# A change to a kernel

A Trainium2 kernel in raw Bass for eight cores. Each change is traced through the code before it is run; then its result is given, and at the end why.

## The inputs

From the reference program:

~~~python
kernel_name = 'mk_recurrent_d2_jaxref_r8_a1a90c'
~~~

The reference program's inputs, by name, type and shape, before any split over the cores:

~~~text
L0_attn_x: float32 [4, 1024, 128]
L0_attn_g1: float32 [128]
L0_attn_b1: float32 [128]
L0_attn_Wqkv_a: float32 [128, 384]
L0_attn_bqkv_a: float32 [384]
L0_attn_Wp_a: float32 [128, 128]
L0_attn_bp_a: float32 [128]
L0_attn_Wqkv_s: float32 [128, 384]
L0_attn_bqkv_s: float32 [384]
L0_attn_Wo_s: float32 [128, 128]
L0_attn_bo_s: float32 [128]
L0_attn_Wo: float32 [128, 128]
L0_attn_bo: float32 [128]
L0_attn_gm: float32 [128]
L0_attn_bm: float32 [128]
L0_attn_W1: float32 [128, 512]
L0_attn_b1m: float32 [512]
L0_attn_W2: float32 [512, 128]
L0_attn_b2m: float32 [128]
L0_ffn_W_fc: float32 [512, 128]
L0_ffn_ln_w: float32 [512]
L0_ffn_ln_b: float32 [512]
L0_ffn_W_proj: float32 [128, 512]
L1_attn_wq: float32 [1024, 128]
L1_attn_wk: float32 [1024, 128]
L1_attn_wv: float32 [1024, 128]
L1_attn_wo: float32 [128, 1024]
L1_ffn_w_gate: float32 [352, 128]
L1_ffn_w_up: float32 [352, 128]
L1_ffn_w_down: float32 [128, 352]
~~~

## The kernel

This version passes the check below. Parts that the changes do not touch are left out, as marked.

~~~python
from contextlib import ExitStack
import numpy as np
import concourse.bass as bass
from concourse import mybir
F32 = mybir.dt.float32
F32R = mybir.dt.float32r
BF16 = mybir.dt.bfloat16
I32 = mybir.dt.int32
ALU = mybir.AluOpType
ACT = mybir.ActivationFunctionType
X = mybir.AxisListType.X
NB, L, C = 1, 1024, 128
NCORES, NSEQ = 8, 4
P = 128
T = L // P
H0, E0 = 16, 8
GH = 4
# ... lines 18 to 20 left out
FI = 352
QB = 16
# ... lines 23 to 52 left out
    def __init__(self, sem, per_seq, before=0):
        self.sem, self.per_seq, self.before = sem, per_seq, before
    def __call__(self, b, count):
        return self.sem, b * self.per_seq + (self.before + count)
TQ = T // 2
SLOTS = (3, 2, 1, 0)
WIDTH = [2 * P * (j + 1) for j in range(TQ)]
P_AT = [sum(WIDTH[:j]) for j in range(TQ)]
GROUPS = (((4, 2), (5, 2)), ((6, 3), (2, 1)), ((7, 3), (3, 1)), ((0, 0),), ((1, 0),))
NG = len(GROUPS)
NPT = 3
# ... lines 64 to 90 stand in the diff
def program(nc, x, head_w, wv_t, wo_t, wtab, vtab, rtab, ctab, w_gate, w_up, w_down, out):
    with ExitStack() as ctx:
        def sb(name, shape, dt=F32):
            return ctx.enter_context(nc.sbuf_tensor(name, shape, dt))
        def sem(name):
            return ctx.enter_context(nc.semaphore(name))
        def sig(name, per_seq, before=0):
# ... lines 98 to 101 left out
        ident = cst[:, C_ID:C_ID + P]
# ... lines 103 to 117 left out
        half = sb("half", [P, 4])
        wgT = sb("wgT", [P, 2, FI])
        xs = sb("xs", [P, T, C])
        xn = sb("xn", [P, T, C])
        xa = sb("xa", [P, T, C])
        tmp = sb("tmp", [P, T, C])
# ... lines 124 to 127 left out
        wdT = xaT[:, TQ * P:TQ * P + 3 * P].rearrange("p (k n) -> p k n", k=3)
# ... lines 129 to 131 left out
        gate = sb("gate", [P, T, C])
# ... lines 133 to 149 left out
        wo = sb("wo", [P, NPAIR, C])
# ... lines 151 to 157 left out
        with ExitStack() as layer0:
            def sb0(name, shape, dt=F32):
                return layer0.enter_context(nc.sbuf_tensor(name, shape, dt))
# ... lines 161 to 178 left out
        if True:
            def sb1(name, shape, dt=F32):
                return ctx.enter_context(nc.sbuf_tensor(name, shape, dt))
            kT_hi, kT_lo = ([sb1(f"kT_{part}{k}", [P, L], F32R) for k in range(2)] for part in ("hi", "lo"))
            qT_hi, qT_lo = ([sb1(f"qT_{part}{k}", [P, TQ * P], F32R) for k in range(2)] for part in ("hi", "lo"))
            vall = [sb1(f"vall{k}", [P, T, 2, 4 * E1]) for k in range(2)]
            wqkT = sb1("wqkT", [P, 2, NPAIR, P])
            pb_more = [sb1(f"pb{k}", [P, 2560]) for k in range(2)]
# ... lines 187 to 199 stand in the diff
        x1q = s0[:, 0:TQ, :]
        pair = [ctx.enter_context(nc.psum_tensor(f"pair{i}", [P, 2, 512], F32)) for i in range(4)]
        def flat(k):
            return pair[k][:, :, :].rearrange("p a n -> p (a n)")
# ... lines 204 to 209 left out
        def bank(n):
            return pair[n // 2][:, n % 2, :]
# ... lines 212 to 261 left out
        g_ready = sem("g_ready")
        s_full = sem("scores_filled")
        s_max = sem("scores_max")
        s_exp = sem("scores_exp")
# ... lines 266 to 277 stand in the diff
        k_full = sem("k_filled")
        k_hi = sem("k_hi_ready")
        k_lo = sem("k_lo_ready")
# ... lines 281 to 283 left out
        x_full = sem("ffn_filled")
        x_by_a = sem("ffn_drained_by_scalar")
        x_by_v = sem("ffn_drained_by_vector")
# ... lines 287 to 295 left out
        ready = sem("result_ready")
        block = ctx.enter_context(nc.Block())
        def drained(eng, b, name):
            k = JOB[name]
            eng.wait_ge(*(by_v if JOBS[k][1] == "v" else by_a)(b, drained_count(k)))
        def scores_of(j, h):
# ... lines 302 to 318 stand in the diff
                return x_by_v, int(n[1]) + 1
            return x_by_a, X_BY_A.index(n) + 1
        def v_ready(eng, p):
# ... lines 322 to 325 left out
        def _(sp):
            sp.dma_start(xs[:, :, :], x.rearrange("(t p) c -> p t c", p=P)).then_inc(x_in.sem, 16)
# ... lines 328 to 333 left out
            for k in range(2):
                sp.dma_start(wo[k * E1:(k + 1) * E1, :, :], wo_t[:, k * NPAIR:(k + 1) * NPAIR, :]).then_inc(hw_in, 16)
            sp.wait_ge(xb_ready.sem, 1)
            drained(sp, 0, "xnT")
            for k, w in enumerate((w_gate, w_up)):
                sp.dma_start(wnat[:, k, 0:2, :], w[0:2 * P, :].rearrange("(t p) c -> p t c", p=P)).then_inc(wstage_in, 16)
                sp.dma_start(wnat[0:FI - 2 * P, k, 2, :], w[2 * P:FI, :]).then_inc(wstage_in, 16)
            sp.dma_start(xn[:, 6:8, :].rearrange("p t c -> p (t c)"), w_down[:, 0:2 * P]).then_inc(wstage_in, 16)
            sp.dma_start(wdn_rest[:, :], w_down[:, 2 * P:FI]).then_inc(wstage_in, 16)
            sp.wait_ge(ready, 1)
            sp.dma_start(out.rearrange("(t p) c -> p t c", p=P), xdq).then_inc(stored.sem, 16)
            sp.wait_ge(*stored(0, 16))
        @block.gpsimd
        def _(pool):
# ... lines 348 to 351 left out
            def rstd(b, k, dst, src):
                pool.wait_ge(*stat_in(b, k + 1))
                pool.tensor_tensor(dst, src, mhalf[:, :], ALU.pow).then_inc(rstd_out.sem, 1)
# ... lines 355 to 359 left out
            for k, w in enumerate((W_FC, W_PROJ)):
                m = wts[:, w:w + FF]
                above, below = ((linT, sumT)[k][:, n * FF:(n + 1) * FF] for n in range(2))
                pool.tensor_scalar(above, m, half[:, k:k + 1], None, ALU.is_gt).then_inc(tern_own, 1)
                pool.tensor_scalar(below, m, half[:, 2 + k:3 + k], None, ALU.is_lt).then_inc(tern_own, 1)
                pool.wait_ge(tern_own, 2 * (k + 1))
                pool.tensor_tensor(m, above, below, ALU.subtract).then_inc(tern_ready, 1)
            for b in range(NB):
# ... lines 368 to 371 left out
                def link(ins):
                    step(ins)
                    pool.wait_ge(*p_own(b, steps[0]))
# ... lines 375 to 378 left out
                pool.tensor_tensor(xa[:, :, :], xn[:, :, :], row[:, R_BO:R_BO + C].unsqueeze(1)
                                   .broadcast_to([P, T, C]), ALU.add).then_inc(xb_ready.sem, 1)
# ... lines 381 to 442 left out
                for n in range(FP4_STEPS):
                    if n == 3:
                        rstd(b, 3, st[:, 3, :], st[:, 2, :])
                    if n == 10:
                        rstd(b, 4, st[:, 3, :], st[:, 2, :])
                        pool.wait_ge(*xn_ready(b, 4))
                        own_blocks(xnq, xn).then_inc(xnq_ready, 1)
                        pool.wait_ge(xnq_ready, 1)
                    fp4_step(0, n)
                own_blocks(x1q, x1).then_inc(x1q_ready, 1)
# ... lines 453 to 456 left out
        def _(act):
# ... lines 458 to 463 left out
            for dst, src, n in ((ident_b, C_ID, P), (causal_b, C_CAUS, 2 * P)):
                act.activation(dst[:, :], cst[:, src:src + n], ACT.Copy).then_inc(set_a, 1)
# ... lines 466 to 470 left out
            for b in range(NB):
# ... lines 472 to 537 left out
                act.activation(gate[:, :, :], jtiles("ffn"), ACT.Silu).then_inc(by_a.sem, 1)
# ... lines 539 to 545 left out
                for n, at in enumerate((2, 3, 6, 7)):
                    act.wait_ge(g_full, n + 1)
                    act.activation(wqkT[:, n // 2, 4 * (n % 2):4 * (n % 2) + 4, :].rearrange("p h c -> p (h c)"), bank(at),
                                   ACT.Copy).then_inc(g_ready, 1)
# ... lines 550 to 556 stand in the diff
                    act.wait_ge(q_full, i + 1)
                    act.activation(qT_hi[i % 2][:, :], ring_bank("q", i), ACT.Copy, scale=L1_SCALE).then_inc(q_hi, 1)
                def exp(i, n, h):
                    j = SLOTS[n]
                    act.wait_ge(s_max, (i * TQ + n) * 2 + h + 1)
                    act.activation(pb[2 * (i % 2) + h][:, P_AT[j]:P_AT[j] + WIDTH[j]], scores_of(j, h), ACT.Exp,
# ... lines 563 to 569 stand in the diff
                def v_part(m):
                    act.wait_ge(v_full, m + 1)
                    act.activation(vall[m // T][:, m % T, :, :].rearrange("p h e -> p (h e)"), ring_bank("v", m), ACT.Copy)\
                       .then_inc(v_by_a, 1)
                def rdenT_part(p):
                    act.wait_ge(r_full, p + 1)
                    if p:
                        act.wait_ge(o_ready, p)
                    act.activation(rdT, ring_bank("rd", p), ACT.Copy).then_inc(rT_ready, 1)
                def fp4_parts(part):
                    act.wait_ge(fp4_done, part)
                    if part == 1:
                        src, size = xnq.rearrange("p t n -> p (t n)"), TQ * C
                        act.wait_ge(xnq_ready, 1)
                    else:
                        src, size = hh[:, (part - 2) * 2:(part - 1) * 2, :].rearrange("p t n -> p (t n)"), HALF
                        act.wait_ge(x_by_v, 2 * (part - 1))
                    act.activation(fa[:, 0:size], src, ACT.Abs).then_inc(fp4_abs, 1)
                    act.activation(fs[:, 0:size], src, ACT.Sign).then_inc(fp4_abs, 1)
                def ffn_part(name):
                    if name[0] == "u":
                        return
                    src = ring_bank("x", name)
                    act.wait_ge(x_full, X_JOBS.index(name) + 1)
                    if name == "xqT":
                        act.activation(xaT[:, 0:TQ * P], src, ACT.Copy).then_inc(x_by_a, 1)
                    elif name[0] == "w":
                        k = int(name[1])
                        n = min(P, FI - k * P)
# ... lines 599 to 604 stand in the diff
                        act.activation(sg[:, int(name[1]) % 2, :], src[:, 0:FI], ACT.Silu).then_inc(x_by_a, 1)
                    else:
                        k = int(name[3])
                        n = min(P, FI - k * P)
                        act.activation(hqT[k][0:n, :], src[0:n, :], ACT.Copy).then_inc(x_by_a, 1)
# ... lines 610 to 658 stand in the diff
                    for name in X_AT.get(i, ()):
                        ffn_part(name)
                    if i == 3:
# ... lines 662 to 670 stand in the diff
            def bc(ap, n):
                return ap.unsqueeze(2).broadcast_to([P, ap.shape[1], n])
            def bcm(ap, n):
# ... lines 674 to 678 left out
            def center_step(link, src, step):
                if step == 0:
                    link(dve.tensor_reduce(st[:, 0, :], src, X, ALU.add))
# ... lines 682 to 695 left out
            def fp4_scales(link, part, *srcs):
                at = part * (WN // QB)
                first = at
                for src in srcs:
                    n = src.shape[1] * src.shape[2] // QB
                    link(dve.tensor_reduce(qsc[:, 0, at:at + n], src.rearrange("p t (n q) -> p (t n) q", q=QB), X,
                                           ALU.max, apply_absolute_value=True))
                    at += n
                sc, rs = qsc[:, 0, first:at], qsc[:, 1, first:at]
                link(dve.tensor_scalar(sc, sc, 1.0 / 6.0, 1e-12, ALU.mult, ALU.max))
                link(dve.reciprocal(rs, sc))
                dve.tensor_scalar(sc, sc, 0.5, None, ALU.mult).then_inc(fp4_scale, 1)
            def scale_xn(link, b):
                dve.wait_ge(*rstd_out(b, 1))
                dve.tensor_tensor(xn[:, :, :], xc[:, :, :], bc(st[:, 3, :], C), ALU.mult).then_inc(xn_ready.sem, 1)
                link(dve.tensor_tensor(st[:, 1, :], st[:, 3, :], st[:, 3, :], ALU.mult))
                link(dve.scalar_tensor_tensor(st[:, 7, :], st[:, 6, :], 1.0 / C, st[:, 1, :], ALU.mult, ALU.mult))
                dve.tensor_scalar(st[:, 4, :], st[:, 7, :], LN_EPS, None, ALU.add).then_inc(stat_in.sem, 1)
            def scale_xa(b):
                dve.wait_ge(*rstd_out(b, 2))
                dve.wait_ge(*xn_ready(b, 1))
                dve.tensor_tensor(xa[:, :, :], xn[:, :, :], bc(st[:, 5, :], C), ALU.mult).then_inc(xn_ready.sem, 1)
# ... lines 718 to 729 left out
            dve.tensor_tensor(bsum[:, :], vec[:, V_BPA:V_BPA + 1], vec[:, V_BOS:V_BOS + 1], ALU.add).then_inc(set_v, 1)
# ... lines 731 to 736 left out
            for b in range(NB):
                own[0] = 0
                def link(ins):
                    own[0] += 1
                    ins.then_inc(v_own, 1)
                    dve.wait_ge(v_own, setup_steps + own[0])
# ... lines 743 to 760 left out
                for k in range(2):
                    full(f"v{k}")
                    dve.tensor_tensor(val[:, 4 * k:4 * k + 4, :],
                                      jflat(f"v{k}").rearrange("p (t n) -> p t n", n=2 * C),
                                      bcm(row[:, R_BV:R_BV + 2 * C], 4), ALU.add).then_inc(by_v.sem, 1)
# ... lines 766 to 812 left out
                def win_extract(n):
                    dve.wait_ge(*win_pv(b, 4 * n + 4))
                    dve.tensor_reduce(winT[:, n * P:(n + 1) * P], pick(n), X, ALU.add).then_inc(win_out.sem, 1)
# ... lines 816 to 831 left out
                def lin_extract(n):
                    at = slice(n * P, (n + 1) * P)
                    dve.wait_ge(*lin_pv(b, 4 * n + 4))
                    link(dve.tensor_reduce(red[:, :], pick(n), X, ALU.add))
                    src = red
                    if n:
                        link(dve.tensor_tensor(red2[:, :], red[:, :], interT[:, at], ALU.add))
                        src = red2
                    dve.tensor_tensor(linT[:, at], src[:, :], rdenT[:, at], ALU.mult).then_inc(lin_out.sem, 1)
                full("den")
                dve.tensor_scalar(z1[:, :], jflat("den"), 1e-6, None, ALU.add).then_inc(by_v.sem, 1)
                for s in range(4 * T + 4):
# ... lines 844 to 847 left out
                    if s % 4 == 1 and s // 4 < T:
                        at = slice(s // 4 * P, (s // 4 + 1) * P)
# ... lines 850 to 852 left out
                        dve.reciprocal(rdenT[:, at], z1[:, at]).then_inc(v_own, 1)
# ... lines 854 to 868 left out
                    if 28 <= s < 28 + T:
                        t = s - 28
                        dve.tensor_scalar(hid[:, t, :], hid[:, t, :], hst[:, 1, t:t + 1], hst[:, 4, t:t + 1],
                                          ALU.add, ALU.mult).then_inc(hid_norm.sem, 1)
                full("mixed")
                dve.wait_ge(*xb_ready(b, 1))
                dve.tensor_tensor(s0[:, :, :], jtiles("mixed"), xa[:, :, :], ALU.add).then_inc(by_v.sem, 1)
# ... lines 876 to 878 left out
                link(dve.tensor_tensor(s0[:, :, :], s0[:, :, :], bcm(row[:, R_B2:R_B2 + C], T), ALU.add))
                drained(dve, b, "ffn")
                link(dve.tensor_tensor(tmp[:, :, :], s0[:, :, :], gate[:, :, :], ALU.mult))
                link(dve.tensor_tensor(s0[:, :, :], tmp[:, :, :], xs[:, :, :], ALU.add))
                full("mlp")
                dve.tensor_tensor(tmp[:, :, :], jtiles("mlp"), gate[:, :, :], ALU.mult).then_inc(by_v.sem, 1)
                drained(dve, b, "mlp")
                link(dve.tensor_tensor(x1[:, :, :], tmp[:, :, :], s0[:, :, :], ALU.add))
                center(link, b, 4, x1[:, :, :])
                dve.tensor_tensor(xn[:, :, :], xc[:, :, :], bc(st[:, 3, :], C), ALU.mult).then_inc(xn_ready.sem, 1)
                dve.wait_ge(*xn_ready(b, 4))
# ... lines 890 to 896 stand in the diff
                def q_lo_part(i):
                    dve.wait_ge(q_hi, i + 1)
                    dve.scalar_tensor_tensor(qT_lo[i % 2][:, :], ring_bank("q", i), L1_SCALE, qT_hi[i % 2][:, :],
                                             ALU.mult, ALU.subtract).then_inc(q_lo, 1)
                def row_max(i, n, h):
                    j = SLOTS[n]
                    dve.wait_ge(s_full, (i * TQ + n) * 2 + h + 1)
                    dve.tensor_reduce(nm1[:, i % 2, h, j:j + 1], scores_of(j, h), X, ALU.max, negate=True).then_inc(s_max, 1)
                def row_rden(p):
                    dve.wait_ge(s_exp, (p + 1) * 2 * TQ)
                    if p == 0:
                        dve.wait_ge(x1q_ready, 1)
                    link(dve.reciprocal(rd1[:, :, :], dn1[:, p % 2, :, :]))
                    dve.tensor_copy(rd_wide, rd1[:, :, :].rearrange("p h j -> p j h").unsqueeze(3)
# ... lines 911 to 926 stand in the diff
                       .then_inc(v_by_v, 1)
                def ffn_part(name):
                    if name[0] == "u":
                        t = int(name[1])
                        dve.wait_ge(x_full, X_JOBS.index(name) + 1)
                        dve.wait_ge(x_by_a, X_BY_A.index(f"g{t}") + 1)
                        dve.tensor_tensor(hh[:, t, :], ring_bank("x", name)[:, 0:FI], sg[:, t % 2, :], ALU.mult)\
                           .then_inc(x_by_v, 1)
# ... lines 935 to 996 stand in the diff
                return pe.matmul(o, lhsT, rhs, start=start, stop=stop, **kw)
            pe.wait_ge(cst_in, 16)
            pe.wait_ge(pool_const, 3)
            pe.wait_ge(abs_sums, 2)
            mm(bank(7)[:, 0:2], ones[:, :], rsum[:, :]).then_inc(set_pe, 1)
            for b in range(NB):
# ... lines 1003 to 1029 left out
                for k in range(2):
                    begin(f"v{k}")
                    for t in range(4 * k, 4 * k + 4):
                        for a, w in enumerate((W_QKVA, W_QKVS)):
                            at = (t % 4) * 2 * C + a * C
# ... lines 1035 to 1050 left out
                for s in range(4 * T + 5):
# ... lines 1052 to 1055 left out
                    if s < 4 * T:
                        n, g = s // 4, s % 4
                        rows, j0 = slice(64 * (g // 2), 64 * (g // 2) + 64), GH * (g % 2)
# ... lines 1059 to 1101 left out
                for n in range(T + 1):
# ... lines 1103 to 1110 left out
                    for t in range(2 * n, min(2 * n + 2, T)):
# ... lines 1112 to 1117 left out
                        mm(bank(4 + t % 2), xnT[:, t * P:(t + 1) * P], wfc).then_inc(fc_full.sem, 1)
# ... lines 1119 to 1131 left out
                for a in range(2):
                    at = slice(a * 512, (a + 1) * 512)
# ... lines 1134 to 1165 left out
                for t in range(T):
                    for f in range(FB):
                        ins = mm(jtiles("mlp")[:, t, :], h1T[:, f, t * P:(t + 1) * P],
# ... lines 1169 to 1171 left out
                for n, at in enumerate((2, 3, 6, 7)):
                    for k in range(4):
                        at_p = 4 * (n % 2) + k
                        ins = pe.transpose(bank(at)[:, k * P:(k + 1) * P], hw[:, at_p, n // 2, :], ident)
                    ins.then_inc(g_full, 1)
                pe.wait_ge(*xn_ready(b, 4))
                pe.wait_ge(g_ready, 4)
# ... lines 1179 to 1188 stand in the diff
                def proj_q(i):
                    mm(take("q", i), wqkT[:, 0, i, :], xqT).then_inc(q_full, 1)
                def scores(i, *slots):
                    k = i % 2
                    for n in slots:
                        j = SLOTS[n]
                        if n == 0:
                            pe.wait_ge(k_lo, 2 * i + 2)
                            pe.wait_ge(q_lo, i + 1)
                            if i:
                                pe.wait_ge(s_exp, i * 2 * TQ)
                        else:
                            pe.wait_ge(s_exp, i * 2 * TQ + 2 * min(n, 2))
                        w = WIDTH[j]
                        y = slice(j * P, (j + 1) * P)
                        for at in range(0, w, 512):
                            to = min(w, at + 512)
                            for m, (q_part, k_part) in enumerate(((qT_hi, kT_hi), (qT_hi, kT_lo), (qT_lo, kT_hi))):
                                for h in range(2):
                                    rows = slice(E1 * h, E1 * h + E1)
                                    mm(scores_of(j, h)[:, at:to], q_part[k][rows, y], k_part[k][rows, at:to],
                                       start=(m == 0), stop=(m == 2), skip_group_check=True)
                        for h in range(2):
                            mm(scores_of(j, h)[:, w - 2 * P:w], ident_b[:, :], causal_b[:, :], start=False,
                               skip_group_check=True).then_inc(s_full, 1)
                def project_v(m):
                    o = take("v", m)
                    w = wv[:, :].rearrange("p (k h e) -> p k h e", k=2, e=E1)[:, :, 4 * (m // T):4 * (m // T) + 4, :]
                    t = m % T
                    for k in range(2):
# ... lines 1219 to 1235 stand in the diff
                    for j in range(TQ):
                        ins = pe.transpose(o[:, j * P:(j + 1) * P],
                                           rd_wide[:, j, :, :].rearrange("p h e -> p (h e)"), ident)
# ... lines 1239 to 1246 stand in the diff
                            pe.wait_ge(o_ready, p)
                    at = 0
                    for k, (kb, j0) in enumerate(GROUPS[g]):
                        to = at + (TQ - j0) * P
                        for h in range(2):
                            ins = mm(bank(6)[E1 * h:E1 * h + E1, j0 * P:TQ * P],
                                     vall[p // 4][:, kb, h, (p % 4) * E1:(p % 4) * E1 + E1], pt[n % NPT][h][:, at:to],
# ... lines 1254 to 1270 stand in the diff
                    elif name[0] == "w":
                        k = int(name[1])
                        n = min(P, FI - k * P)
                        pe.wait_ge(fp4_done, 1)
                        for a in range(2):
                            pe.transpose(o[:, a * P:(a + 1) * P], wdq[:, (3 * a + k) * P:(3 * a + k + 1) * P], ident)
                        ins = pe.transpose(o[0:n, 2 * P:3 * P], wdq[:, 6 * P + k * P:6 * P + k * P + n], ident)
                    elif name[0] in "gu":
                        t = int(name[1])
                        if name == "g0":
                            pe.wait_ge(x_by_a, X_BY_A.index("xqT") + 1)
                        ins = mm(o[:, 0:FI], xaT[:, t * P:(t + 1) * P], wgT[:, "gu".index(name[0]), :])
                    else:
# ... lines 1284 to 1286 left out
                        for t in range(TQ):
                            ins = pe.transpose(o[0:n, t * P:(t + 1) * P], hh[:, t, k * P:k * P + n], ident)
                    ins.then_inc(x_full, 1)
                drained(pe, b, "x1T")
                proj_k(0, 0)
                proj_k(0, 1)
                for j in range(TQ):
                    for k in range(2):
                        ins = mm(bank(6)[:, j * P:(j + 1) * P], xn[:, 2 * j + k, :], sel[k], start=(k == 0), stop=(k == 1))
                ins.then_inc(xq_full, 1)
# ... lines 1297 to 1353 stand in the diff
    a = {k.removeprefix("L"): np.asarray(v) for k, v in inputs.items()}
    qk = np.stack([a["1_attn_wq"].reshape(H1, E1, C), a["1_attn_wk"].reshape(H1, E1, C)], axis=1)
    hw = qk.reshape(2, H1 // 2, 2, E1, C).transpose(0, 3, 1, 2, 4).reshape(P, H1 // 2, 2, C)
# ... lines 1357 to 1393 left out
~~~

## The check

Each version is built for the chip and then run in the instruction-level simulator with its race detector on. The run must end, and the outputs must be finite and agree with the reference within bounds. A version can fail by a data race, a semaphore race, a deadlock, NaN or inf, wrong values, a read of memory that it has not written, or a refusal by the build. The simulator fills memory that was never written with NaN and refuses most reads of bytes that still belong to an earlier tile. The race detector takes semaphore waits and drains, with what follows from them, as order. Queue order serves between TensorE's matmuls and transposes, except in the row-tile case below; on another engine it does not order a compute instruction's write after an earlier compute instruction's read, whatever the distance. It also counts as data races, when nothing orders them, two engines on one PSUM bank and 32-partition quadrant, reads included; two matmuls from different row tiles of one tiling mode into one bank and quadrant; and two Pool instructions in which different Q7 cores both read or both write the same 16 partitions, the cores being counted from each operand's start partition. A wait on an engine's compute instruction covers its earlier compute instructions. Most reads of SBUF or PSUM bytes last written under another tensor's name are refused, padding included.

## Change 1, to the kernel above

~~~diff
--- before.py
+++ after.py
@@ -64,27 +64,36 @@
 NPAIR = H1 // 2
 PW = 2 * E1
 V_ALL, V_AHEAD = 2 * T, T
-X_AT = {1: ("w0", "w1"), 2: ("w2", "xqT"), 3: ("g0", "u0", "g1", "u1"), 4: ("g2", "u2", "g3", "u3"),
-        6: ("hqT0",), 7: ("hqT1", "hqT2")}
-X_JOBS = [name for names in X_AT.values() for name in names] + ["down"]
+X_AT = {1: ("w0", "w1", "w2"), 2: ("xqT",), 3: ("g0", "u0", "g1", "u1", "g2", "u2", "g3", "u3"),
+        7: ("hqT0", "hqT1", "hqT2"), 8: ("down",)}
+X_JOBS = [name for names in X_AT.values() for name in names]
 X_BY_A = [name for name in X_JOBS if name[0] != "u"]
 def v_tiles_of(i):
     return range(V_AHEAD + 2 * (i - 1), V_AHEAD + 2 * i) if 1 <= i <= (V_ALL - V_AHEAD) // 2 else range(0)
 def ring_order():
     uses = [("k", 0, 0), ("k", 0, 1), ("q", 0)]
-    for i in range(NPAIR + 1):
-        heads = lambda *groups: [("t", i - 1, g, h) for g in groups for h in range(2)]
-        more = i + 1 < NPAIR
-        uses += heads(0, 1, 2) if i else [("v", m) for m in range(3)]
-        uses += [("k", i + 1, a) for a in range(2)] if more else []
-        uses += heads(3) if i else [("v", m) for m in range(3, 5)]
-        uses += [("q", i + 1)] if more else []
-        uses += heads(4) + [("rd", i - 1)] if i else [("v", m) for m in range(5, V_AHEAD)]
+    for i in range(NPAIR + 2):
+        p, r, more = i - 1, i - 2, i + 1 < NPAIR
+        pair = 0 <= p < NPAIR
+        uses += [("rd", r), ("t", r, 3, 0)] if r >= 0 else []
+        uses += [("t", p, 0, 0)] if pair else []
+        uses += [("k", i + 1, 1)] if more else []
+        uses += [("out", 1)] if r == NPAIR - 1 else []
+        uses += [("t", p, 1, 0), ("t", p, 1, 1)] if pair else []
+        uses += [("v", m) for m in range(4)] if i == 0 else []
+        uses += [("out", 0)] if r == NPAIR // 2 - 1 else []
+        uses += [("t", p, 2, 0), ("t", p, 2, 1)] if pair else []
+        uses += [("q", i + 1), ("k", i + 1, 0)] if more else []
+        uses += [("t", p, 0, 1)] if pair else []
+        uses += [("v", m) for m in range(4, V_AHEAD)] if i == 0 else []
+        uses += [("t", p, 4, 1), ("t", p, 4, 0), ("t", p, 3, 1)] if pair else []
         uses += [("v", m) for m in v_tiles_of(i)]
         uses += [("x", name) for name in X_AT.get(i, ())]
-    return uses + [("x", "down")]
+    return uses
 RING = ring_order()
 RING_AT = {use: at for at, use in enumerate(RING)}
+RING_BANKS = (4, 5, 7)
+T_ORDER = ((0, 1, 2, 4, 3), (1, 2, 0, 4, 3))
 HALF = TQ // 2 * FI
 WN = 2 * 3 * P + FI
 FP4_STEPS = 18
@@ -187,13 +196,17 @@
             fa, fs, fy, fz0, fz1 = (sb1(f"fp4_{k}", [P, WN]) for k in "asyzw")
             hh = sb1("hh", [P, TQ, FI])
             wdq = hh[:, :, :].rearrange("p t n -> p (t n)")[:, 0:WN]
-        hqT = [w.rearrange("p t c -> p (t c)") for w in (xs[:, 0:TQ, :], xs[:, TQ:T, :], xn[:, 0:TQ, :])]
+        v_flat = vall[0][:, :, :, :].rearrange("p t h e -> p (t h e)")
+        hqT = [v_flat[:, k * 512:(k + 1) * 512] for k in range(3)]
+        acc = v_flat[:, 3 * 512:4 * 512].rearrange("p (t c) -> p t c", t=TQ)
+        resid = v_flat[:, 4 * 512:5 * 512].rearrange("p (t c) -> p t c", t=TQ)
         pb = [probs[:, k * 2560:(k + 1) * 2560] for k in range(2)] + [w[:, :] for w in pb_more]
         spare = [probs[:, 5120 + k * 512:5120 + (k + 1) * 512] for k in range(2)]
         tail = [w[:, TQ:T, :].rearrange("p t c -> p (t c)") for w in (gate, s0)]
         pt = [spare, [sumT[:, k * 512:(k + 1) * 512] for k in range(2)], tail]
         hw_flat = hw[:, :, :, :].rearrange("p h k c -> p (h k c)")
-        oT = [hw_flat[:, k * 512:(k + 1) * 512] for k in range(2)]
+        oT = [hw_flat[:, k * 512:(k + 1) * 512] for k in range(2)] \
+            + [w.rearrange("p t c -> p (t c)") for w in (xs[:, 0:TQ, :], xs[:, TQ:T, :])]
         rdT, xqT = (hw_flat[:, k * 512:(k + 1) * 512] for k in range(2, 4))
         xnq = xa[:, TQ:T, :]
         xdq = xa[:, 0:TQ, :]
@@ -266,12 +279,13 @@
         r_ready = sem("rden_ready")
         r_full = sem("rden_transposed")
         rT_ready = sem("rdenT_ready")
-        t_full = sem("probs_transposed")
+        t_full = (sem("probs_transposed_a"), sem("probs_transposed_b"))
         t_a = sem("probsT_by_scalar")
         t_b = sem("probsT_by_vector")
         pv_done = sem("pv_done")
         o_ready = sem("head_out_ready")
-        o_done = sem("out_projected")
+        out_full = sem("out_projected")
+        out_half = sem("out_first_half")
         v_full = sem("v_filled")
         v_by_a = sem("v_by_scalar")
         v_by_v = sem("v_by_vector")
@@ -302,17 +316,23 @@
             at = 512 if j == 0 else 0
             return flat(h)[:, at:at + WIDTH[j]]
         def ring_bank(*use):
-            return bank(4 + RING_AT[use] % 2)
+            return bank(RING_BANKS[RING_AT[use] % 3])
+        def k_count(i, a):
+            return 2 * i + 1 + (a if i == 0 else 1 - a)
+        def t_count(p, g, h):
+            return p * NG + T_ORDER[h].index(g) + 1
         def ring_released(use):
             kind, n = use[0], use[1]
             if kind == "t":
-                return (t_a, t_b)[use[3]], n * NG + use[2] + 1
+                return (t_a, t_b)[use[3]], t_count(*use[1:])
             if kind == "k":
-                return k_lo, 2 * n + use[2] + 1
+                return k_lo, k_count(n, use[2])
             if kind == "q":
                 return q_lo, n + 1
             if kind == "rd":
                 return rT_ready, n + 1
+            if kind == "out":
+                return out_half, 1
             if kind == "v":
                 return (v_by_a, v_by_v)[n % 2], n // 2 + 1
             if n[0] == "u":
@@ -550,7 +570,7 @@
                 act.wait_ge(xq_full, 1)
                 act.activation(xqT, bank(6), ACT.Copy).then_inc(xq_ready, 1)
                 def k_hi_part(i, a):
-                    act.wait_ge(k_full, 2 * i + a + 1)
+                    act.wait_ge(k_full, k_count(i, a))
                     act.activation(kT_hi[i % 2][:, a * 512:(a + 1) * 512], ring_bank("k", i, a), ACT.Copy)\
                        .then_inc(k_hi, 1)
                 def q_hi_part(i):
@@ -563,7 +583,7 @@
                                    bias=nm1[:, i % 2, h, j:j + 1], accum_out=dn1[:, i % 2, h, j:j + 1]).then_inc(s_exp, 1)
                 def pt_part(p, g):
                     n = p * NG + g
-                    act.wait_ge(t_full, 2 * n + 1)
+                    act.wait_ge(t_full[0], t_count(p, g, 0))
                     if n >= NPT:
                         act.wait_ge(pv_done, n - NPT + 1)
                     act.activation(pt[n % NPT][0], ring_bank("t", p, g, 0), ACT.Copy).then_inc(t_a, 1)
@@ -599,6 +619,8 @@
                         for a in range(2):
                             act.activation(wgT[:, a, k * P:k * P + n], src[:, a * P:a * P + n], ACT.Copy)
                         act.activation(wdT[0:n, k, :], src[0:n, 2 * P:3 * P], ACT.Copy).then_inc(x_by_a, 1)
+                    elif name == "down":
+                        act.activation(gate[:, 0:TQ, :], src.rearrange("p (t c) -> p t c", t=TQ), ACT.Silu).then_inc(x_by_a, 1)
                     elif name[0] == "g":
                         if name == "g0":
                             act.wait_ge(x1q_ready, 1)
@@ -610,49 +632,44 @@
                 k_hi_part(0, 0)
                 k_hi_part(0, 1)
                 q_hi_part(0)
-                for i in range(NPAIR + 1):
-                    p, now, more = i - 1, i < NPAIR, i + 1 < NPAIR
-                    if i:
+                for i in range(NPAIR + 2):
+                    p, r, now, more = i - 1, i - 2, i < NPAIR, i + 1 < NPAIR
+                    behind = 0 <= p < NPAIR
+                    if r >= 0:
+                        rdenT_part(r)
+                        pt_part(r, 3)
+                    if behind:
                         pt_part(p, 0)
+                    if more:
+                        k_hi_part(i + 1, 1)
                     if now:
                         exp(i, 0, 0)
-                    if i:
+                        exp(i, 0, 1)
+                    if behind:
                         pt_part(p, 1)
-                    else:
+                    if i == 0:
                         v_part(0)
-                    if now:
-                        exp(i, 0, 1)
-                    if i:
+                        v_part(2)
+                    if i == 1:
+                        fp4_parts(1)
+                    if behind:
                         pt_part(p, 2)
-                    else:
-                        v_part(2)
-                    if i == 2:
-                        fp4_parts(1)
                     if now:
                         exp(i, 1, 0)
-                    if more:
-                        k_hi_part(i + 1, 0)
-                    if now:
                         exp(i, 1, 1)
                     if more:
-                        k_hi_part(i + 1, 1)
-                    if i:
-                        pt_part(p, 3)
-                    else:
+                        q_hi_part(i + 1)
+                        k_hi_part(i + 1, 0)
+                    if i == 0:
                         v_part(4)
+                        v_part(6)
                     if now:
                         exp(i, 2, 0)
                         exp(i, 2, 1)
-                    if more:
-                        q_hi_part(i + 1)
-                    if now:
                         exp(i, 3, 0)
                         exp(i, 3, 1)
-                    if i:
+                    if behind:
                         pt_part(p, 4)
-                        rdenT_part(p)
-                    else:
-                        v_part(6)
                     for m in v_tiles_of(i):
                         if m % 2 == 0:
                             v_part(m)
@@ -662,9 +679,6 @@
                         fp4_parts(2)
                     if i == 5:
                         fp4_parts(3)
-                act.wait_ge(x_full, len(X_JOBS))
-                act.activation(gate[:, 0:TQ, :], ring_bank("x", "down").rearrange("p (t c) -> p t c", t=TQ), ACT.Silu)\
-                   .then_inc(x_by_a, 1)
         @block.vector
         def _(dve):
             own = [0]
@@ -890,7 +904,7 @@
                 full("x1T")
                 dve.tensor_copy(xnT[:, :], jflat("x1T")).then_inc(by_v.sem, 1)
                 def k_lo_part(i, a):
-                    dve.wait_ge(k_hi, 2 * i + a + 1)
+                    dve.wait_ge(k_hi, k_count(i, a))
                     at = slice(a * 512, (a + 1) * 512)
                     dve.tensor_tensor(kT_lo[i % 2][:, at], ring_bank("k", i, a), kT_hi[i % 2][:, at], ALU.subtract)\
                        .then_inc(k_lo, 1)
@@ -911,16 +925,16 @@
                                     .broadcast_to([P, TQ, 2, E1])).then_inc(r_ready, 1)
                 def pt_part(p, g):
                     n = p * NG + g
-                    dve.wait_ge(t_full, 2 * n + 2)
+                    dve.wait_ge(t_full[1], t_count(p, g, 1))
                     if n >= NPT:
                         dve.wait_ge(pv_done, n - NPT + 1)
                     dve.tensor_copy(pt[n % NPT][1], ring_bank("t", p, g, 1)).then_inc(t_b, 1)
                 def out_part(p):
                     dve.wait_ge(rT_ready, p + 1)
                     dve.wait_ge(pv_done, (p + 1) * NG)
-                    if p >= 2:
-                        dve.wait_ge(o_done, p - 1)
-                    dve.tensor_tensor(oT[p % 2], bank(6), rdT, ALU.mult).then_inc(o_ready, 1)
+                    if p == NPAIR // 2:
+                        dve.wait_ge(out_half, 1)
+                    dve.tensor_tensor(oT[p % 4], bank(6), rdT, ALU.mult).then_inc(o_ready, 1)
                 def v_part(m):
                     dve.wait_ge(v_full, m + 1)
                     dve.tensor_copy(vall[m // T][:, m % T, :, :].rearrange("p h e -> p (h e)"), ring_bank("v", m))\
@@ -935,62 +949,67 @@
                 k_lo_part(0, 0)
                 k_lo_part(0, 1)
                 q_lo_part(0)
-                for i in range(NPAIR + 1):
-                    p, now, more = i - 1, i < NPAIR, i + 1 < NPAIR
+                for i in range(NPAIR + 2):
+                    p, r, now, more = i - 1, i - 2, i < NPAIR, i + 1 < NPAIR
+                    behind = 0 <= p < NPAIR
                     if now:
                         row_max(i, 0, 0)
-                    if i:
-                        pt_part(p, 0)
-                    else:
+                        row_max(i, 0, 1)
+                    if more:
+                        k_lo_part(i + 1, 1)
+                    if r >= 0:
+                        out_part(r)
+                    if behind:
+                        pt_part(p, 1)
+                    if i == 0:
                         v_part(1)
-                    if now:
-                        row_max(i, 0, 1)
-                    if i:
-                        pt_part(p, 1)
-                        pt_part(p, 2)
-                        row_rden(p)
+                        v_part(3)
+                    if r == NPAIR // 2 - 1:
+                        dve.wait_ge(out_full, 1)
+                        dve.tensor_copy(acc, ring_bank("out", 0).rearrange("p (t c) -> p t c", t=TQ)).then_inc(out_half, 1)
                     if now:
                         row_max(i, 1, 0)
+                        row_max(i, 1, 1)
+                    if behind:
+                        pt_part(p, 2)
+                        pt_part(p, 0)
                     if more:
-                        k_lo_part(i + 1, 0)
-                    if now:
-                        row_max(i, 1, 1)
-                    if more:
-                        k_lo_part(i + 1, 1)
-                    if i:
-                        pt_part(p, 3)
-                    else:
-                        v_part(3)
+                        q_lo_part(i + 1)
                     if now:
                         row_max(i, 2, 0)
                         row_max(i, 2, 1)
                     if more:
-                        q_lo_part(i + 1)
+                        k_lo_part(i + 1, 0)
                     if now:
                         row_max(i, 3, 0)
                         row_max(i, 3, 1)
-                    if i:
-                        pt_part(p, 4)
-                        out_part(p)
-                    else:
+                    if i == 0:
                         v_part(5)
                         v_part(7)
                         dve.wait_ge(xnq_ready, 1)
                         fp4_scales(link, 1, xnq)
+                    if behind:
+                        pt_part(p, 4)
+                        pt_part(p, 3)
+                        row_rden(p)
                     for m in v_tiles_of(i):
                         if m % 2:
                             v_part(m)
                     for name in X_AT.get(i, ()):
                         ffn_part(name)
-                    if i in (3, 4):
-                        dve.wait_ge(x_by_v, 2 * (i - 2))
-                        fp4_scales(link, i - 1, hh[:, 2 * (i - 3):2 * (i - 2), :])
+                    if i == 3:
+                        for k in range(2):
+                            dve.wait_ge(x_by_v, 2 * (k + 1))
+                            fp4_scales(link, 2 + k, hh[:, 2 * k:2 * k + 2, :])
                 dve.wait_ge(x_by_a, len(X_BY_A))
-                dve.wait_ge(o_done, NPAIR)
+                dve.wait_ge(out_half, 1)
                 dve.wait_ge(x1q_ready, 1)
-                acc = bank(7).rearrange("p (t c) -> p t c", t=TQ)
                 link(dve.tensor_tensor(tmp[:, 0:TQ, :], acc, gate[:, 0:TQ, :], ALU.mult))
-                dve.tensor_tensor(xdq, tmp[:, 0:TQ, :], x1q, ALU.add).then_inc(ready, 1)
+                link(dve.tensor_tensor(resid, tmp[:, 0:TQ, :], x1q, ALU.add))
+                dve.wait_ge(out_full, 2)
+                last = ring_bank("out", 1).rearrange("p (t c) -> p t c", t=TQ)
+                link(dve.tensor_tensor(tmp[:, 0:TQ, :], last, gate[:, 0:TQ, :], ALU.mult))
+                dve.tensor_tensor(xdq, tmp[:, 0:TQ, :], resid, ALU.add).then_inc(ready, 1)
         @block.tensor
         def _(pe):
             def mm(o, lhsT, rhs, start=True, stop=True, **kw):
@@ -1179,10 +1198,11 @@
                 transpose_tiles("x1T", xn)
                 def take(*use):
                     at = RING_AT[use]
-                    if at < 2:
+                    if at < 3:
                         drained(pe, b, "x1T")
+                        pe.wait_ge(g_ready, 4)
                     else:
-                        pe.wait_ge(*ring_released(RING[at - 2]))
+                        pe.wait_ge(*ring_released(RING[at - 3]))
                     return ring_bank(*use)
                 def proj_k(i, a):
                     mm(take("k", i, a), wqkT[:, 1, i, :], xnT[:, a * 512:(a + 1) * 512]).then_inc(k_full, 1)
@@ -1219,17 +1239,16 @@
                         ins = mm(o[:, k * 256:(k + 1) * 256], xnT[:, t * P:(t + 1) * P],
                                  w[:, k, :, :].rearrange("p h e -> p (h e)"))
                     ins.then_inc(v_full, 1)
-                def transposes(p, g):
+                def transposes(p, g, h):
+                    o = take("t", p, g, h)
                     pe.wait_ge(s_exp, 2 * (p * TQ + (TQ - min(j for _, j in GROUPS[g]))))
-                    for h in range(2):
-                        o = take("t", p, g, h)
-                        at = 0
-                        for kb, j0 in GROUPS[g]:
-                            for j in range(j0, TQ):
-                                ins = pe.transpose(o[:, at:at + P],
-                                                   pb[2 * (p % 2) + h][:, P_AT[j] + kb * P:P_AT[j] + (kb + 1) * P], ident)
-                                at += P
-                        ins.then_inc(t_full, 1)
+                    at = 0
+                    for kb, j0 in GROUPS[g]:
+                        for j in range(j0, TQ):
+                            ins = pe.transpose(o[:, at:at + P],
+                                               pb[2 * (p % 2) + h][:, P_AT[j] + kb * P:P_AT[j] + (kb + 1) * P], ident)
+                            at += P
+                    ins.then_inc(t_full[h], 1)
                 def transpose_rden(p):
                     o = take("rd", p)
                     pe.wait_ge(r_ready, p + 1)
@@ -1239,8 +1258,8 @@
                     ins.then_inc(r_full, 1)
                 def pv(p, g):
                     n = p * NG + g
-                    pe.wait_ge(t_a, n + 1)
-                    pe.wait_ge(t_b, n + 1)
+                    pe.wait_ge(t_a, t_count(p, g, 0))
+                    pe.wait_ge(t_b, t_count(p, g, 1))
                     if g == 0:
                         v_ready(pe, p)
                         if p:
@@ -1254,17 +1273,25 @@
                                      start=(g == 0 and k == 0), skip_group_check=True)
                         at = to
                     ins.then_inc(pv_done, 1)
-                def project_out(p):
-                    pe.wait_ge(o_ready, p + 1)
-                    for t in range(TQ):
-                        ins = mm(bank(7)[:, t * C:(t + 1) * C], oT[p % 2][:, t * P:(t + 1) * P], wo[:, p, :],
-                                 start=(p == 0 and t == 0), skip_group_check=True)
-                    ins.then_inc(o_done, 1)
+                def project_out(half, *pairs):
+                    o = ring_bank("out", half)
+                    for p in pairs:
+                        pe.wait_ge(o_ready, p + 1)
+                        for t in range(TQ):
+                            ins = mm(o[:, t * C:(t + 1) * C], oT[p % 4][:, t * P:(t + 1) * P], wo[:, p, :],
+                                     start=(p == 4 * half and t == 0), skip_group_check=True)
+                    if p == 4 * half + 3:
+                        ins.then_inc(out_full, 1)
                 def ffn(name):
+                    o = take("x", name)
                     if name == "down":
-                        return
-                    o = take("x", name)
-                    if name == "xqT":
+                        pe.wait_ge(x_by_a, X_BY_A.index("hqT2") + 1)
+                        for t in range(TQ):
+                            for k in range(3):
+                                n = min(P, FI - k * P)
+                                ins = mm(o[:, t * C:(t + 1) * C], hqT[k][0:n, t * P:(t + 1) * P], wdT[0:n, k, :],
+                                         start=(k == 0), stop=(k == 2))
+                    elif name == "xqT":
                         pe.wait_ge(fp4_done, 2)
                         for t in range(TQ):
                             ins = pe.transpose(o[:, t * P:(t + 1) * P], xdq[:, t, :], ident)
@@ -1297,57 +1324,63 @@
                 pe.wait_ge(xq_ready, 1)
                 proj_q(0)
                 pe.wait_ge(set_a, 2)
-                for i in range(NPAIR + 1):
-                    p, now, more = i - 1, i < NPAIR, i + 1 < NPAIR
+                for i in range(NPAIR + 2):
+                    p, r, now, more = i - 1, i - 2, i < NPAIR, i + 1 < NPAIR
+                    behind = 0 <= p < NPAIR
                     if now:
                         scores(i, 0)
-                    if i:
-                        transposes(p, 0)
-                        transposes(p, 1)
-                        pv(p, 0)
-                        transposes(p, 2)
-                        pv(p, 1)
-                    else:
-                        for m in range(3):
+                    if r >= 0:
+                        transpose_rden(r)
+                        transposes(r, 3, 0)
+                    if behind:
+                        transposes(p, 0, 0)
+                    if more:
+                        proj_k(i + 1, 1)
+                    if r == NPAIR - 1:
+                        take("out", 1)
+                        project_out(1, 4, 5, 6)
+                    if r >= 0:
+                        pv(r, 3)
+                        pv(r, 4)
+                    if behind:
+                        transposes(p, 1, 0)
+                        transposes(p, 1, 1)
+                    if i == 0:
+                        for m in range(4):
+                            project_v(m)
+                    if r == NPAIR // 2 - 1:
+                        take("out", 0)
+                        project_out(0, 0, 1, 2, 3)
+                    if now:
+                        scores(i, 1)
+                    if behind:
+                        transposes(p, 2, 0)
+                        transposes(p, 2, 1)
+                    if more:
+                        proj_q(i + 1)
+                        proj_k(i + 1, 0)
+                    if behind:
+                        transposes(p, 0, 1)
+                    if i == 0:
+                        for m in range(4, V_AHEAD):
                             project_v(m)
                     if now:
-                        scores(i, 1)
-                    if more:
-                        proj_k(i + 1, 0)
-                        proj_k(i + 1, 1)
-                    if i:
+                        scores(i, 2)
+                    if behind:
+                        pv(p, 0)
+                        pv(p, 1)
+                    if now:
+                        scores(i, 3)
+                    if behind:
+                        transposes(p, 4, 1)
+                        transposes(p, 4, 0)
+                        transposes(p, 3, 1)
                         pv(p, 2)
-                        transposes(p, 3)
-                        if i >= 2:
-                            project_out(i - 2)
-                    else:
-                        for m in range(3, 5):
-                            project_v(m)
-                    if now:
-                        scores(i, 2, 3)
-                    if more:
-                        proj_q(i + 1)
-                    if i:
-                        pv(p, 3)
-                        transposes(p, 4)
-                        transpose_rden(p)
-                        pv(p, 4)
-                    else:
-                        for m in range(5, V_AHEAD):
-                            project_v(m)
                     for m in v_tiles_of(i):
                         project_v(m)
                     for name in X_AT.get(i, ()):
                         ffn(name)
-                pe.wait_ge(x_by_a, X_BY_A.index("hqT2") + 1)
-                down = take("x", "down")
-                for t in range(TQ):
-                    for k in range(3):
-                        n = min(P, FI - k * P)
-                        ins = mm(down[:, t * C:(t + 1) * C], hqT[k][0:n, t * P:(t + 1) * P], wdT[0:n, k, :],
-                                 start=(k == 0), stop=(k == 2))
-                ins.then_inc(x_full, 1)
-                project_out(NPAIR - 1)
+                project_out(1, 7)
 def kernel(**inputs):
     import concourse.bacc as bacc
     from concourse.bass_utils import run_bass_kernel_spmd
~~~

### Trace

1. The diff, hunk by hunk.
 - `X_AT`, `X_JOBS`: the FFN jobs are regrouped and "down" becomes an entry at i=8. `ring_order` is rewritten over `NPAIR + 2` trips. `RING_BANKS = (4, 5, 7)` and `T_ORDER` are new.
 - `hqT`, `acc`, `resid` become views of `vall[0]`. `oT` grows to four buffers, two of them in `xs`.
 - Semaphores: `t_full` is split in two. `o_done` gives way to `out_full` and `out_half`.
 - `ring_bank` is modulo 3. `k_count`, `t_count` and the release of "out" are new.
 - ACT: `k_hi_part` and `pt_part` take the new counts, "down" becomes a Silu in `ffn_part`, and the loop is reordered.
 - DVE: `k_lo_part`, `pt_part`, `out_part`, the loop and the final combine change.
 - PE: `take` looks three uses back, `transposes` goes per head, `project_out` per half, "down" moves into `ffn`, and the loop is reordered.

2. Constants. T = 1024/128 = 8, TQ = 4 and NG = 5. `V_ALL, V_AHEAD = 2 * T, T` gives 16 and 8. `vall[m // T]` with `vall[p // 4]` over two tensors fits NPAIR = 8. One `t` of `vall[0]` is 2*256 = 512 floats, so `hqT` takes t = 0..2, `acc` t = 3 and `resid` t = 4, inside 4096.

3. Do the `vall[0]` views destroy V still in use? Its last reader is `pv(3, 4)` at i=5. `acc` is copied after `dve.wait_ge(out_full, 1)`, which follows `o_ready` 4, which follows `pv_done` 20. `hqT` is written at i=7 after an `x_full` wait on later PE work. The tensor name is unchanged. This closes.

4. Do the sequence counters agree with issue order? PE takes h=0 groups as 0, 1, 2, 4 and then 3 in the next trip, before the next pair's 0: `T_ORDER[0]`. For h=1 it takes 1, 2, 0, 4, 3: `T_ORDER[1]`. For k, pair 0 goes a=0, 1; later pairs go a=1, then a=0, so `k_count(1, 1)` = 3 and `k_count(1, 0)` = 4. ACT and DVE use the same order. The counts are consistent.

5. Does a late `transposes(r, 3, 0)` read `pb` that `exp(i)` overwrites, since r = i-2 has the same parity? ACT runs `pt_part(r, 3)`, with `act.wait_ge(t_full[0], t_count(p, g, 0))`, before `exp(i, 0, 0)`. That wait covers the transpose and the earlier PE reads of h=1. It closes.

6. `sg` is double-buffered with four g/u pairs now in one trip. g2 writes `sg[:, 0]`, which u0 reads. The take of g2 waits on the use three back, u0, through `x_by_v` 1, and ACT waits for g2's `x_full`. For g3 the use three back is u1. This closes.

7. Ring order against PE order in the first trip. RING begins: 0 k(0,0), 1 k(0,1), 2 q0, and for i=0: 3 k(1,1), 4..7 v0..v3, 8 q1, 9 k(1,0), 10 v4, 11 v5, 12 v6, 13 v7. PE at i=0 issues `scores(0, 0)`, `proj_k(1, 1)`, v0..v3, `scores(0, 1)`, `proj_q(1)`, `proj_k(1, 0)`, v4..v7, `scores(0, 2)`, `scores(0, 3)`. The take order matches the list.

8. Can each of those takes be released?
 - k(1,1) at 3 waits k(0,0): `k_lo` 1, done before the loop.
 - v0 at 4 waits k(0,1): `k_lo` 2. v1 at 5 waits q0: `q_lo` 1.
 - v2 at 6 waits k(1,1): `k_lo` 3. DVE does `k_lo_part(1, 1)` after `row_max(0, 0, 0)` and `row_max(0, 0, 1)`, which need only `scores(0, 0)`. Released.
 - v3 at 7 waits v0, which ACT drains after `exp(0, 0, 1)`. Released.
 - q1 at 8 waits v1 and k(1,0) at 9 waits v2. Both drain.
 - v4 at 10 waits v3, drained by DVE. v5 at 11 waits q1: `q_lo` 2, which DVE reaches after `row_max(0, 1, ·)`; `scores(0, 1)` was issued earlier, and ACT runs `q_hi_part(1)` after the two exps of slot 1. Released.
 - v6 at 12 waits RING[9] = k(1,0), through `return k_lo, k_count(n, use[2])`: `k_lo` must reach 4.

9. Does `k_lo` reach 4 while PE stands at v6? The increments so far are two for pair 0 and one for k(1,1), total 3. The fourth is DVE's `k_lo_part(i + 1, 0)`. DVE's order at i=0 is `q_lo_part(i + 1)`, then `row_max(i, 2, 0)`, `row_max(i, 2, 1)`, and only then `k_lo_part(i + 1, 0)`.
 `row_max(0, 2, 0)` waits `dve.wait_ge(s_full, (i * TQ + n) * 2 + h + 1)`, which is 5. `scores(0, 0)` and `scores(0, 1)` give 4. The fifth increment belongs to `scores(0, 2)`, which PE issues after `for m in range(4, V_AHEAD): project_v(m)`.

10. Can anything break that ring? ACT may finish `k_hi_part(1, 0)` and `v_part(4)`, but it does not increment `k_lo` or `s_full`; the printed code increments each in one place only. PE's queue holds `scores(0, 2)` behind its own wait in `take("v", 6)`. DVE's queue holds `k_lo_part(1, 0)` behind its wait in `row_max(0, 2, 0)`. The Trainium skill's page "Trainium Architecture" gives each engine its own instruction stream, synchronized by semaphores, so neither wait is bypassed. The cycle is PE v6 → `k_lo` 4 → DVE row_max → `s_full` 5 → PE `scores(0, 2)`, behind v6. It does not depend on timing.

11. Is it only the first trip? In later trips the uses after k(i+1, 0) are t(p,0,1), t(p,4,1), t(p,4,0). The one that needs k(i+1, 0) released is t(p,4,0), issued after `scores(i, 2)` and `scores(i, 3)`, so `row_max` can proceed. The steady loop is sound here; the four V tiles placed before `scores(0, 2)` are the exception.

12. Other places. `oT[0]` is reused at p=4 behind `out_half` 1. The bank of ("out", 1) has no later ring use, so its accumulation across `project_out(1, 4, 5, 6)` and `project_out(1, 7)` is undisturbed. The final `resid` and `tmp` steps use `link`. No fault shows there.

13. The cycle is met in layer 1's first trip, on every schedule, before any V tile past v5 is projected. No data fault was found ahead of it. The forecast is a hang: PE waits for `k_lo` 4, DVE waits for `s_full` 5, ACT stops soon after, and the output DMA never gets `ready`.

Verdict before the run: it deadlocks (chance of passing: 3 in 100).

### Result

The version deadlocked.

~~~text
DeadlockException: Deadlock detected!
simulate(): machine quiescent with 64 timeline(s) still parked — deadlock:
  core 0 I-1759: parked on SemWait { wait: SyncWait { sync_type: semaphore, id: 151, ant_name: Some("scores_filled"), wait_mode: sem_ge_imm, wait_value: Some(5), wait_reg: None }, receive_overhead_ns: 7 }
  core 0 I-229: parked on SemWait { wait: SyncWait { sync_type: semaphore, id: 179, ant_name: Some("fp4_abs_sign"), wait_mode: sem_ge_imm, wait_value: Some(4), wait_reg: None }, receive_overhead_ns: 8 }
  core 0 I-3050: parked on SemWait { wait: SyncWait { sync_type: semaphore, id: 170, ant_name: Some("k_lo_ready"), wait_mode: sem_ge_imm, wait_value: Some(4), wait_reg: None }, receive_overhead_ns: 29 }
[cut]
~~~

## Trying a fix

Steps 8 to 10 found this. I-1759, parked on scores_filled 5, is DVE's row_max(0, 2, 0); I-3050, on k_lo_ready 4, is PE's take of v6. I-229, on fp4_abs_sign 4, is likely Pool awaiting ACT's fp4_parts(1). The message is cut thereafter.

~~~diff
--- before.py
+++ after.py
@@ -976,10 +976,8 @@
                     if more:
                         q_lo_part(i + 1)
+                        k_lo_part(i + 1, 0)
                     if now:
                         row_max(i, 2, 0)
                         row_max(i, 2, 1)
-                    if more:
-                        k_lo_part(i + 1, 0)
-                    if now:
                         row_max(i, 3, 0)
                         row_max(i, 3, 1)
~~~

PE issues proj_k(i + 1, 0), and ACT runs k_hi_part(i + 1, 0), without needing slot 2, so the moved k_lo_part can finish and raise k_lo to 4 for v6. The order of k_lo increments, the ring and the buffers stay the same. Later trips only release that bank earlier. The remaining risk is a fault hidden behind the hang, in the left-out parts, the fp4 handshakes or the last two trips; recounting the printed waits shows none. Chance of passing: 84 in 100.

The patched version passed the check.

The run confirms that the cycle is gone and that no other fault in the check's reach was hidden behind it; the patched version was not run on a chip. The patch cures the fault and keeps the whole new ring. It gives up an overlap: in each trip with a next pair, the slot 2 row maxima now stand behind the wait for `k_hi`. The reading of I-229, marked likely, rests on left-out lines.

## Why change 1 failed

The rule is in the code: each engine's stream is in order, so a parked wait holds what follows, and a `take` may only wait on a release that needs nothing PE issues later. Before the change, `k_lo_part(i + 1, 0)` stood behind `row_max(i, 1, 0)`, whose `scores(i, 1)` PE had already issued. A chip would hang likewise, its engines waiting on the same semaphores (not run).

The trace in hindsight. The forecast was right. Steps 7 to 10 decided it. Step 11 stands on recount: PE takes t(p,4,0), the use that waits for k(i+1, 0), after `scores(i, 3)`. The result settles the doubt of step 10, whether another engine could break the cycle. The `sg`, `oT` and `vall[0]` findings of steps 3, 6 and 12 agree with the patched version, which keeps those lines and passes.

To carry over. When a bank ring is deepened and its uses reordered, find for each `take` the use that it waits on, and check that the engine releasing that use is not parked on work which the taking engine issues later, the first trip's special uses included.
